# A change to a kernel

A Trainium2 kernel in raw Bass. Each change is traced through the code before it is run; then its result is given, and at the end why.

## The inputs

The reference program's inputs, by name, type and shape:

~~~text
L0_attn_a_hidden_states: float32 [2, 1024, 256]
L0_attn_a_Wq: float32 [256, 256]
L0_attn_a_bq: float32 [256]
L0_attn_a_Wk: float32 [256, 256]
L0_attn_a_bk: float32 [256]
L0_attn_a_Wv: float32 [256, 256]
L0_attn_a_bv: float32 [256]
L0_attn_a_Wo: float32 [256, 256]
L0_attn_a_bo: float32 [256]
L0_attn_b_wq: float32 [256, 256]
L0_attn_b_wk: float32 [256, 64]
L0_attn_b_wv: float32 [256, 64]
L0_attn_b_wo: float32 [256, 256]
L0_ffn_w_gate: float32 [256, 1024]
L0_ffn_w_up: float32 [256, 1024]
L0_ffn_w_down: float32 [1024, 256]
~~~

## The kernel

This version passes the check below. Parts that the changes do not touch are left out, as marked.

~~~python
from contextlib import ExitStack
import concourse.bass as bass
from concourse import mybir
F32 = mybir.dt.float32
BF16 = mybir.dt.bfloat16
ALU = mybir.AluOpType
ACT = mybir.ActivationFunctionType
AX = mybir.AxisListType
P = 128
BATCH, SEQ, D = 2, 1024, 256
TOKENS = BATCH * SEQ
TILES = TOKENS // P
BT = SEQ // P
DK = D // P
HEADS, HD = 32, 8
KV_HEADS = 8
WINDOW = 128
MASK = -10000000000.0
SCALE = 1.0 / float(HD) ** 0.5
EPS = 1e-5
INNER = 1024
BANK = 512
HALF = SEQ // BANK
GH = 4
GPB = HEADS // GH
GROUPS = BATCH * GPB
PARTS = 3
BLOCKS = 6
RUNS = ((0, 3), (3, 2), (5, 1))
ROWS = HD * BLOCKS
PAR = 64
UNITS = HALF * BT
CHUNKS = GH * BT
CPH = CHUNKS // HALF
LAG = 2
TILE_AT = 10
SHIFT = 3
TURN = 5
LEAD = CHUNKS - 2 * SHIFT
PRING = 4
CH = TOKENS // BANK
CT = BANK // P
BAND_AT = 7 * P
AREA = 23552
TWO_ONES = (1.0019378662109375, -1.0058441162109375)
VW = 32
def masked_blocks(unit):
    qh, kt = divmod(unit, BT)
    return [(kind, kt + kind - qh * (BANK // P)) for kind in (0, 1)
            if kt + kind < BT and (kt + kind) // (BANK // P) == qh]
def chunk_of(c):
    qh, r = divmod(c, CPH)
    head, qt = divmod(r, BT // HALF)
    return qh, head, qt
EVENTS = GH * UNITS + 2 * HALF
POOL_BANKS = (6, 0, 1, 7)
def freed_by(a, g):
    return EVENTS * (GROUPS * a + g)
def exp_event(a, g, u, head, ahead=True):
    start = isinstance(g, int) and g == 0 and u < LAG
    return freed_by(a, g) + GH * u + head + start + (u >= LAG) + (u >= BT + LAG) + (u >= TURN) + (
        u >= BT + TURN and ahead)
def turn_event(a, g, qh):
    if qh:
        return freed_by(a, g) + GH * TURN + 1
    if isinstance(g, int) and g == 0:
        return freed_by(a, 0)
    return freed_by(a, g) - EVENTS + GH * (BT + TURN) + 3
def ctx_event(a, g, qh):
    if qh == 0:
        return freed_by(a, g) + GH * (BT + LAG) + 2
    if isinstance(g, int) and g == GROUPS - 1:
        return freed_by(a, GROUPS) - 1
    return freed_by(a, g) + EVENTS + GH * LAG
# ... lines 75 to 78 left out
        last = g == GROUPS - 1
# ... lines 80 to 95 left out
    bank, needs = {}, {}
# ... lines 97 to 105 left out
BANK_OF, NEEDS = share_banks()
MASKED_UNITS = [u for u in range(UNITS) if masked_blocks(u)]
MPG = len(MASKED_UNITS)
def hybrid_kernel(nc, x_in, wq_a, bq_a, wk_a, bk_a, wv_a, bv_a, wo_a, bo_a,
                  wq_b, wk_b, wv_b, wo_b, w_gate, w_up, w_down, out):
    ctx = ExitStack()
    with ctx:
        def sb(name, shape, dt=F32):
            return ctx.enter_context(nc.sbuf_tensor(name, shape, dt))
        def sem(name):
            return ctx.enter_context(nc.semaphore(name))
        def dram(name, shape, dt):
            return nc.dram_tensor(name, shape, dt, kind="Internal").ap()
# ... lines 119 to 123 left out
        ctx_rows = [dram(f"ctx_rows{a}", (GROUPS, GH, VW, SEQ), F32) for a in range(2)]
        inv_rows = [dram(f"inv_rows{a}", (BATCH, HEADS, SEQ), F32) for a in range(2)]
        x = sb("x", [P, TILES, D])
        xn = sb("xn", [P, BT, D])
# ... lines 128 to 138 left out
        wkv_b = [sb(f"wkv_b{i}", [P, DK, KV_HEADS * HD]) for i in range(2)]
        wg = sb("wg", [P, DK, INNER])
        wu = sb("wu", [P, DK, INNER])
        wd = sb("wd", [P, INNER // P, D])
        bqk = sb("bqk", [P, 2, DK])
        bv_rows = sb("bv_rows", [P, D])
# ... lines 145 to 153 left out
        mT = sb("mT", [CPH * PARTS, HALF, P], BF16)
        sums = sb("sums", [P, BATCH, 2 * P])
        isums = sb("isums", [P, BATCH, 2 * P])
        area = sb("area", [P, AREA])
        def carve(at, shape, dt):
            n = 1
            for size in shape:
                n *= size
            end = at + n * (4 if dt == F32 else 2) // 4
            assert end <= AREA, end
            v = area[:, at:end]
            if dt != F32:
                v = v.bitcast(dt)
            names = "abcd"[:len(shape)]
            return v.rearrange("p (" + " ".join(names) + ") -> p " + " ".join(names),
                               **dict(zip(names, shape))), end
# ... lines 170 to 181 left out
        q_max_end = at
        hid, at = carve(0, [2, INNER // P, BANK], F32)
        gated, at = carve(at, [2, BANK], F32)
        mag, at = carve(at, [4, BANK], F32)
# ... lines 186 to 207 left out
        def xn_of(k, c):
            return xn_b if k == 2 and c >= 2 else xn
        psum = ctx.enter_context(nc.psum_tensor("psum", [P, 8, BANK], F32))
# ... lines 211 to 219 left out
        mrow_stored = sem("mrow_stored")
# ... lines 221 to 230 left out
        proj_ready, hi_done, rest_done, mid_done, lo_done = (
            sem(s) for s in ("proj_ready", "hi_done", "rest_done", "mid_done", "lo_done"))
        v_ready, v_done = sem("v_ready"), sem("v_done")
        vaug_ready = sem("vaug_ready")
        max_ready, max_used = sem("max_ready"), sem("max_used")
        split_done, mparts_ready = sem("split_done"), sem("mparts_ready")
        mT_ready, bank_freed = sem("mT_ready"), sem("bank_freed")
        st_ready, masked, pv_done = (sem(s) for s in ("st_ready", "masked", "pv_done"))
        isums_ready, ctxn_ready, o_ready = sem("isums_ready"), sem("ctxn_ready"), sem("o_ready")
        mask_started, max_started = sem("mask_started"), sem("max_started")
        x_biased, x_attended, x_fed = sem("x_biased"), sem("x_attended"), sem("x_fed")
        gate_ready, up_ready, silu_done, hid_done, mag_done, wins_done, tally_done, tally2_done, sparse_done, down_ready = (
            sem(s) for s in ("gate_ready", "up_ready", "silu_done", "hid_done", "mag_done", "wins_done",
                             "tally_done", "tally2_done", "sparse_done", "down_ready"))
        QUARTERS = [
            [(0, 0, P), (1, 0, P), (0, 1, P), (1, 1, P)],
            [(0, 0, P), (1, 0, KV_HEADS * HD), (0, 1, P)],
        ]
        PCH = [2 * len(q) for q in QUARTERS]
        PBASE = [0, BATCH * PCH[0]]
        VCH = [BT // 2, 1]
        VBASE = [0, BATCH * VCH[0]]
        def v_bank(a, b, v):
            if a:
                return 7 if b else 4
            return 4 + v if b == 0 and v < V_EARLY else 6 + v % 2
        ORDER = [[(0, 0), (1, 0), (0, 1), (1, 1), (2, 0), (3, 0), (2, 1), (3, 1)],
                 [(0, 0), (1, 0), (2, 0), (0, 1), (1, 1), (2, 1)]]
        def proj_bank(a, b, i):
            if a == 1 and b == 0:
                return 6 + i % 2
            if a == 1:
                return (0, 1, 2, 0, 1, 0)[i]
            return i % 2 if b else i % 4
        def turned_banks(k, c):
            if k == 2 and c == 3:
                return (0, 1)
            if k % 2 and c == 3:
                return (4, 5)
            return (2, 3) if (k == 2 and c == 2) or (k % 2 and c == 0) else (6, 7)
        O_BANKS = [(2, 3), (4, 5), (6, 7), (6, 7)]
        SD = 16 * len(RUNS)
        NQ = [len(q) for q in QUARTERS]
        QBASE = [0, BATCH * NQ[0]]
        w_a = [[wqkvo[0], wqkvo[1], wqkvo[2], wqkvo[3]], [wqo_b[0], wkv_b[0], wkv_b[1], wqo_b[1]]]
        STACK_DMAS = 64
        V_EARLY = 2
        V_CHUNKS = [(1, 5, CPH + 1, CPH + 3, CPH + 5, CPH + 7), (CPH + 3, CPH + 5, CPH + 7, CPH + 8)]
        V_TILES = BT // len(V_CHUNKS[1])
        P_CHUNKS = [range(0, CPH, 2), range(CPH + 2, CPH + 8, 2)]
        P_FIRST = [0, HALF + 1]
        def in_feed(a, g, c):
            return a == 1 and isinstance(g, int) and g == 0 and c < CPH
        def max_bank(a, g, c):
            return 6 if in_feed(a, g, c) else 2 + 2 * (c % 2)
        def turn_bank(a, g, qh):
            return 6 if in_feed(a, g, CPH * qh) else BANK_OF["turn", g, qh]
        SLOT = [0, 1, 2, 3, 0, 1, 2, 3] + [4, 5, 9, 6, 7, 8]
        def stored(slot, pairs):
            return SD * SLOT[:pairs].count(slot)
        def loads(G, buf):
            return STACK_DMAS // 2 * (G - buf) + STACK_DMAS
        block = ctx.enter_context(nc.Block())
        @block.sync
        def _(sp):
            def load_x(c):
                b, half = divmod(c, HALF)
                sp.dma_start(x[:, c * CT:(c + 1) * CT, :],
                             x_in[b, half * BANK:(half + 1) * BANK].rearrange("(t p) d -> p t d", p=P)
                             ).then_inc(x_loaded[c], 16)
# ... lines 301 to 313 left out
            def load_weights_b():
                for w, src in zip((*wqo_b, *wkv_b), (wq_b, wo_b, wk_b, wv_b)):
                    sp.dma_start(w[:], src.rearrange("(k p) n -> p k n", p=P)).then_inc(w_loaded[1], 16)
            def load_dense_weights():
                for w, src in ((wg, w_gate), (wu, w_up)):
                    sp.dma_start(w[:], src.rearrange("(k p) n -> p k n", p=P)).then_inc(wf_loaded, 16)
                sp.dma_start(wd[:].rearrange("p (h r) n -> p h r n", h=2),
                             w_down.rearrange("(h p r) n -> p h r n", h=2, r=4)).then_inc(wf_loaded, 16)
            def store_rows(a, b, j, lo, hi, done):
# ... lines 323 to 325 left out
                for q_part, (blk, many) in enumerate(RUNS):
# ... lines 327 to 333 left out
                    else:
                        stacks = ((q_stacks, k_stacks), (q_stacks_b, None))[a][w]
                        dst = stacks[g0 + lo // (GH * HD):g0 + hi // (GH * HD), :, :, to, :].rearrange(
                            "g h d k t -> (g h d) k t")
                    sp.dma_start(dst, src).then_inc(done, 16)
            def split_whole(a, b, j):
                sp.wait_ge(lo_done, PBASE[a] + b * PCH[a] + ORDER[a].index((j, 1)) + 1)
            def store_stacks(a, b, quarters):
                for j in quarters:
# ... lines 343 to 358 left out
            def store_first_stacks():
                for j in range(2):
                    split_whole(0, 0, j)
                    store_rows(0, 0, j, 0, GH * HD, lead_stored)
                sp.wait_ge(lead_stored, 2 * SD)
                load_max_stack(0, 0, 0)
                for j in range(2):
                    store_rows(0, 0, j, GH * HD, P, stacks_stored[SLOT[j]])
# ... lines 367 to 381 left out
            def load_st_rows(a, g, buf):
                for par in range(2):
                    lo = PAR * par
                    qs = (q_stacks, q_stacks_b)[a]
                    sp.dma_start(q_st[lo:lo + ROWS, buf, :, :],
                                 qs[g, par::2].rearrange("a d k t -> (d k) a t")).then_inc(st_loaded[buf], 16)
                    if a == 0:
                        sp.dma_start(k_st[lo:lo + ROWS, buf, :, :],
                                     k_stacks[g, par::2].rearrange("a d k t -> (d k) a t")).then_inc(st_loaded[buf], 16)
                    else:
                        sp.dma_start(k_st[lo:lo + ROWS, buf, 0, :],
                                     k_stacks_b[g].rearrange("d k t -> (d k) t")).then_inc(st_loaded[buf], 16)
            def load_max_stack(a, g, buf):
                if not isinstance(g, int) or g >= 2 or a:
                    sp.wait_ge(max_ready, CHUNKS * (GROUPS * a + g - 1))
                load_max_rows(a, g, buf)
            def load_st_stack(a, g, buf):
                if not isinstance(g, int) or g >= 2 or a:
                    sp.wait_ge(st_ready, GH * UNITS * (GROUPS * a + g - 1))
                load_st_rows(a, g, buf)
            def move_max(a, g, buf, qh):
                n = HALF * (GROUPS * a + g) + qh
                sp.wait_ge(bank_freed, turn_event(a, g, qh) + 1)
                if not isinstance(g, int) or n >= 4:
                    sp.wait_ge(mrow_loaded, 32 * (n - 3))
# ... lines 407 to 414 left out
            def store_ctx(a, g, qh):
                sp.wait_ge(bank_freed, ctx_event(a, g, qh) + 1)
                sp.dma_start(ctx_rows[a][g, :, :, qh * BANK:(qh + 1) * BANK], ctx_sb[:, qh, :]).then_inc(ctx_stored, 16)
            def group(a, g, buf, first=False, ahead=2):
                if ahead >= 1:
                    load_st_stack(a, g + 1, 1 - buf)
                else:
                    store_inverses(a, 0)
                if not first:
                    store_ctx(a, g - 1, 1)
                move_max(a, g, buf, 1)
                if ahead == 2:
                    load_max_stack(a, g + 2, buf)
                elif ahead == 1:
                    sp.wait_ge(max_ready, CHUNKS * (GROUPS * a + g + 1))
                    for c in range(HALF):
                        load_ctx(a, c)
                else:
                    sp.wait_ge(max_ready, CHUNKS * GROUPS * (a + 1))
                    sp.wait_ge(inv_stored, 16 * (BATCH * a + 1))
                    for c in range(HALF):
                        load_inv(a, c)
                store_ctx(a, g, 0)
                if ahead >= 1:
                    move_max(a, g + 1, 1 - buf, 0)
            def stored_all(a, batches):
                n = QBASE[a] + batches * NQ[a]
                for i in sorted(set(SLOT[QBASE[a]:n])):
                    sp.wait_ge(stacks_stored[i], stored(i, n))
            def load_sums(a, b):
                sp.dma_start(sums[:, b, :],
                             ctx_rows[a][b * GPB:(b + 1) * GPB, :, HD, :].rearrange(
                                 "g i (s c) -> g i s c", c=2 * P)).then_inc(sums_loaded, 16)
            def store_inverses(a, b):
                sp.wait_ge(isums_ready, BATCH * a + b + 1)
                sp.dma_start(inv_rows[a][b].rearrange("h (s c) -> h s c", c=2 * P),
                             isums[:, b, :]).then_inc(inv_stored, 16)
            def load_ctx(a, c):
                b, qh = divmod(c, HALF)
                for m in range(DK):
                    g0 = b * GPB + m * (GPB // DK)
                    sp.dma_start(ctxn[:, c % 2, m, :],
                                 ctx_rows[a][g0:g0 + GPB // DK, :, 0:HD, qh * BANK:(qh + 1) * BANK]
                                 ).then_inc(ctx_loaded[c % 2], 16)
            def load_inv(a, c):
                b, qh = divmod(c, HALF)
                hs = HEADS // DK
                for m in range(DK):
                    sp.dma_start(inv[:, c % 2, m, :],
                                 inv_rows[a][b, m * hs:(m + 1) * hs, qh * BANK:(qh + 1) * BANK].rearrange(
                                     "h (o t) -> h o t", o=1).to_broadcast((hs, HD, BANK))
                                 ).then_inc(ctx_loaded[c % 2], 16)
            for a in range(2):
# ... lines 468 to 485 left out
                if a == 0:
                    load_weights_b()
                stored_all(a, BATCH)
                with sp.Fori(0, GPB // 2) as i:
                    group(a, 2 * i + 1, 1)
# ... lines 491 to 506 left out
                store_inverses(a, 1)
                sp.wait_ge(inv_stored, 16 * BATCH * (a + 1))
                for c in (HALF, HALF + 1):
                    sp.wait_ge(o_ready, 8 * a + 2 * (c - 1))
# ... lines 511 to 519 left out
        def _(pe):
            def norm_transpose(k, c):
                n = 4 * k + c
                if k == 2 and c == 1:
                    pe.wait_ge(rest_done, PBASE[1] + 3)
                if k == 2 and c == 2:
                    pe.wait_ge(hid_done, 32)
                if k % 2 and c == 3:
                    pe.wait_ge(x_fed, 8 * (k // 2) + 2)
                if k == 2 and c == 3:
                    pe.wait_ge(rest_done, PBASE[1] + PCH[1] + 3)
                for tp in range(2):
                    pe.wait_ge(ln_xn, CT * n + 2 * tp + 2)
                    if 2 * n + tp >= 2:
                        pe.wait_ge(ln_evac, 2 * n + tp - 1)
                    for t in range(2):
                        for d in range(DK):
                            mm = pe.transpose(psum[:, turned_banks(k, c)[tp], (t * DK + d) * P:(t * DK + d + 1) * P],
                                              xn_of(k, c)[:, c % 2 * CT + 2 * tp + t, d * P:(d + 1) * P], ident[:])
                    mm.then_inc(ln_tr, 1)
            def project_half(a, b, i):
                j, half = ORDER[a][i]
                w, m, rows = QUARTERS[a][j]
                n = PBASE[a] + b * PCH[a] + i
                if i == 0:
                    pe.wait_ge(w_loaded[1] if a else wqk_loaded, 64 if a else 32)
                pe.wait_ge(ln_evac, 2 * (4 * 2 * a + HALF * b + half) + 2)
                if a == 1 and b == 1 and i < 3:
                    pe.wait_ge(hid_done, 32)
                else:
                    behind = 4 if a == 0 and b == 0 else 2
                    if n >= behind:
                        pe.wait_ge(rest_done, n - behind + 1)
                for k in range(DK):
                    mm = pe.matmul(psum[0:rows, proj_bank(a, b, i), :], w_a[a][w][:, k, m * P:m * P + rows],
                                   xnT[:, k, b * SEQ + half * BANK:b * SEQ + (half + 1) * BANK],
                                   start=(k == 0), stop=(k == DK - 1))
                mm.then_inc(proj_ready, 1)
            def project_v(a, b, v, tiles=None):
                if a == 1:
                    pe.wait_ge(x_fed, 4 + 4 * b)
                elif b == 0 and v == 0:
                    pe.wait_ge(w_loaded[0], 32)
                elif b == 0 and v == V_EARLY:
                    pe.wait_ge(ln_evac, 8)
                width = (D, KV_HEADS * HD)[a]
                per = BANK // width
                n = VBASE[a] + b * VCH[a] + v
                if n >= 2:
                    pe.wait_ge(v_done, n - 1)
                for t in tiles or range(per):
                    tok = b * SEQ + (v * per + t) * P
                    for k in range(DK):
                        mm = pe.matmul(psum[:, v_bank(a, b, v), t * width:(t + 1) * width], xnT[:, k, tok:tok + P],
                                       w_a[a][2][:, k, :], start=(k == 0), stop=(k == DK - 1))
                if not tiles or tiles[-1] == per - 1:
                    mm.then_inc(v_ready, 1)
            def max_scores(a, g, buf, c):
                qh, head, qt = chunk_of(c)
                tile, n = qh * (BT // HALF) + qt, CHUNKS * (GROUPS * a + g) + c
                if c == 0:
                    pe.wait_ge(max_loaded[buf], loads(GROUPS * a + g, buf))
                    if in_feed(a, g, c):
                        pe.wait_ge(rest_done, PBASE[1] + PCH[1])
                if not isinstance(g, int) or n >= 2:
                    pe.wait_ge(max_used, n if in_feed(a, g, c) else n - 1)
                for half in (1, 0):
                    lo = PAR * half
                    mm = pe.matmul(psum[:, max_bank(a, g, c) + half, :],
                                   q_max[lo:lo + ROWS, buf, head, tile * P:(tile + 1) * P],
                                   k_max_b[lo:lo + ROWS, buf, :] if a else k_max[lo:lo + ROWS, buf, head, :],
                                   start=True, stop=True)
                mm.then_inc(max_ready, 1)
            def take_bank(a, *user):
                if NEEDS[user] is not None:
                    pe.wait_ge(bank_freed, freed_by(a, 0) + NEEDS[user] + 1)
                elif a:
                    pe.wait_ge(bank_freed, freed_by(a, 0))
            def turn_max(a, g, qh):
                n = HALF * (GROUPS * a + g) + qh
                pe.wait_ge(mparts_ready, n + 1)
                take_bank(a, "turn", g, qh)
                bank = psum[:, turn_bank(a, g, qh), :].bitcast(BF16)
                pe.transpose(bank[0:CPH * PARTS, 0:P], mparts[:, qh].rearrange("p a c i -> p (a c i)"),
                             ident_bf[:]).then_inc(mT_ready, 1)
            def scores(a, g, buf, u, head, ahead):
                qh, kt = divmod(u, BT)
                if head == 0 and u == 0:
                    pe.wait_ge(st_loaded[buf], loads(GROUPS * a + g, buf))
                if head == 0 and kt == 0:
                    pe.wait_ge(mrow_loaded, 32 * (HALF * (GROUPS * a + g) + qh + 1))
                take_bank(a, "exp", g, u, head)
                lo = PAR * (head % 2)
                pe.matmul(psum[:, BANK_OF["exp", g, u, head], :],
                          k_st[lo:lo + ROWS + PARTS, buf, 0 if a else head // 2, kt * P:(kt + 1) * P],
                          q_st[lo:lo + ROWS + PARTS, buf, head // 2, qh * BANK:(qh + 1) * BANK],
                          start=True, stop=True).then_inc(st_ready, 1)
            def times_v(a, g, buf, u, part, ahead):
                qh, kt = divmod(u, BT)
                if part == 0:
                    if a == 1 and u in MASKED_UNITS:
                        pe.wait_ge(masked, MPG * g + MASKED_UNITS.index(u) + 1)
                    else:
                        pe.wait_ge(bank_freed, exp_event(a, g, u, GH - 1, ahead) + 1)
                    if u == 0:
                        pe.wait_ge(vaug_ready, GROUPS * a + g + 1)
                    if kt == 0:
                        take_bank(a, "ctx", g, qh)
                cols = slice(part * BANK // 2, (part + 1) * BANK // 2)
                for head in range(GH):
                    mm = pe.matmul(psum[head * VW:(head + 1) * VW, BANK_OF["ctx", g, qh], cols], vaug[:, buf, kt, head, :],
                                   probs[:, u % PRING, head, cols], start=(kt == 0 and part == 0),
                                   stop=(kt == BT - 1), skip_group_check=True)
                if part == 1:
                    mm.then_inc(pv_done, 1)
            def group(a, g, buf, first=False, ahead=True):
                for u in range(UNITS):
                    if u == TURN:
                        turn_max(a, g, 1)
                    if u == BT + TURN and ahead:
                        turn_max(a, g + 1, 0)
                    if not ahead and TILE_AT <= u < TILE_AT + CT:
                        project_tile(a, u - TILE_AT)
                    v = (u - LAG) % UNITS
                    of = (a, g, buf, v) if u >= LAG else (a, g - 1, 1 - buf, v)
                    for step in range(2):
                        scores(a, g, buf, u, 2 * step, ahead)
                        c = LEAD + 2 * u + step
                        if c < CHUNKS:
                            max_scores(a, g, buf, c)
                        elif ahead:
                            max_scores(a, g + 1, 1 - buf, c - CHUNKS)
                        if u < LAG and first:
                            scores(a, g, buf, u, 2 * step + 1, ahead)
                        else:
                            scores(a, g, buf, u, 2 * step + 1, ahead)
                            times_v(*of, step, ahead or u < LAG)
            def project_tile(a, tile):
                c, t = divmod(tile, 4)
                pair = t // 2
                if t == 0:
                    pe.wait_ge(ctxn_ready, 4 * a + c + 1)
                if c == 3 and t % 2 == 0:
                    pe.wait_ge(x_attended, 8 * a + 4 + pair + 1)
                for m in range(DK):
                    mm = pe.matmul(psum[:, O_BANKS[c][pair], t % 2 * D:(t % 2 + 1) * D],
                                   ctxn[:, c % 2, m, t * P:(t + 1) * P], w_a[a][3][:, m, :],
                                   start=(m == 0), stop=(m == DK - 1))
                if t % 2:
                    mm.then_inc(o_ready, 1)
            def project_out(a, c):
                for t in range(4):
                    project_tile(a, 4 * c + t)
            def gate_up(f, c, h, leading=(), rows=range(4)):
                pe.wait_ge(ln_evac, 2 * (4 * (2 * f + 1) + c) + 2)
                for r in rows:
                    n = 32 * f + 8 * c + 4 * h + r
                    cols = slice(h * 4 * P + r, (h + 1) * 4 * P, 4)
                    for w, base, done in ((wg, 0, gate_ready), (wu, 2, up_ready)):
                        if n >= 2:
                            pe.wait_ge(hid_done, n - 1)
                        for k in range(DK):
                            mm = pe.matmul(psum[:, base + r % 2, :], w[:, k, cols],
                                           xnT[:, k, c * BANK:(c + 1) * BANK], start=(k == 0), stop=(k == DK - 1))
                        mm.then_inc(done, 1)
                    if leading:
                        max_scores(1, 0, 0, leading[r])
            def down(f, c, first=0, last=INNER // P - 1, leading=()):
                half = INNER // P // 2
                pe.wait_ge(sparse_done, 8 * f + 2 * c + last // half + 1)
                if f == 0 and c == 2 and first == 0:
                    pe.wait_ge(v_done, VBASE[1] + VCH[1])
                if c == 1:
                    pe.wait_ge(ln_evac, 2 * (4 * (2 * f + 1) + 3) + 2)
                for pair in range(2):
                    if c and first == 0:
                        pe.wait_ge(x_fed, 8 * f + 2 * (c - 1) + pair + 1)
                    for t in range(2):
                        tok = (2 * pair + t) * P
                        to = psum[:, 4 + pair, t * D:(t + 1) * D]
                        for i in range(first, last + 1):
                            mm = pe.matmul(to, hid[:, c % 2, i, tok:tok + P], wd[:, i, :],
                                           start=(i == 0 and (c < 3 or t == 0)), stop=(i == INNER // P - 1),
                                           skip_group_check=(c == 3))
                        if t == 1 and last == INNER // P - 1:
                            mm.then_inc(down_ready, 1)
                        if leading:
                            max_scores(1, 0, 0, leading[2 * pair + t])
            def attend(a):
                if a == 0:
                    pe.wait_ge(rest_done, PCH[0])
                else:
                    pe.wait_ge(ln_evac, 2 * (4 * 2 + 2) + 2)
                    pe.wait_ge(rest_done, PBASE[1] + PCH[1] + 3)
                    pe.wait_ge(x_fed, 8)
                for c in range(CPH * a, LEAD):
                    if a == 1 and c == CPH + 1:
                        norm_transpose(2, 3)
                        turn_max(a, 0, 0)
                    if c in P_CHUNKS[a]:
                        project_half(a, 1, P_FIRST[a] + P_CHUNKS[a].index(c))
                    if c in V_CHUNKS[a]:
                        v = V_CHUNKS[a].index(c)
                        if a:
                            project_v(a, 1, 0, tiles=range(V_TILES * v, V_TILES * (v + 1)))
                        else:
                            project_v(a, *divmod(V_EARLY + v, VCH[0]))
                    if a == 0 and c == 1:
                        pe.wait_ge(v_done, V_EARLY)
                    if a == 0 and c == CPH + 3:
                        pe.wait_ge(rest_done, BATCH * PCH[a])
                        turn_max(a, 0, 0)
                    max_scores(a, 0, 0, c)
                pe.wait_ge(rest_done, PBASE[a] + BATCH * PCH[a])
                pe.wait_ge(v_done, VBASE[a] + BATCH * VCH[a])
                group(a, 0, 0, first=True)
                for i in range(0, (GROUPS - 2) // 2):
                    group(a, 2 * i + 1, 1)
                    group(a, 2 * i + 2, 0)
                group(a, GROUPS - 1, 1, ahead=False)
                for u in range(UNITS - LAG, UNITS):
                    for part in range(2):
                        times_v(a, GROUPS - 1, 1, u, part, False)
            pe.wait_ge(const_ready, 1)
            for c in range(HALF):
                norm_transpose(0, c)
                project_half(0, 0, 2 * c)
                project_half(0, 0, 2 * c + 1)
            norm_transpose(0, 2)
            for i in range(4, PCH[0]):
                project_half(0, 0, i)
            norm_transpose(0, 3)
            for v in range(V_EARLY):
                project_v(0, 0, v)
            for a in range(2):
                attend(a)
# ... lines 756 to 759 left out
                gate_up(a, 0, 0)
                pe.wait_ge(bank_freed, freed_by(a, GROUPS))
                norm_transpose(2 * a + 1, 1)
                gate_up(a, 0, 1)
                pe.wait_ge(ln_evac, 2 * (4 * (2 * a + 1) + 1) + 2)
                project_out(a, 2)
                gate_up(a, 1, 0)
                project_out(a, 3)
                down(a, 0)
                gate_up(a, 1, 1)
                norm_transpose(2 * a + 1, 2)
                norm_transpose(2 * a + 1, 3)
                gate_up(a, 2, 0)
                if a == 0:
                    norm_transpose(2, 0)
                    down(a, 1)
                    for i in range(3):
                        project_half(1, 0, i)
                    gate_up(a, 2, 1, rows=range(3))
                    norm_transpose(2, 1)
                    gate_up(a, 2, 1, rows=range(3, 4))
                    for i in range(3, PCH[1]):
                        project_half(1, 0, i)
                    project_v(1, 0, 0)
                    gate_up(a, 3, 0)
                    down(a, 2, leading=range(0, 4))
                    gate_up(a, 3, 1, leading=range(4, 8))
                    down(a, 3, last=INNER // P // 2 - 1, leading=range(8, 12))
                    norm_transpose(2, 2)
                    for i in range(3):
                        project_half(1, 1, i)
                    down(a, 3, first=INNER // P // 2, leading=range(12, 16))
                else:
                    down(a, 1)
                    gate_up(a, 2, 1)
                    gate_up(a, 3, 0)
                    gate_up(a, 3, 1)
                    down(a, 2)
                    down(a, 3, last=INNER // P // 2 - 1)
                    down(a, 3, first=INNER // P // 2)
        @block.scalar
        def _(act):
            def norm(k, c):
                n, lo = 4 * k + c, c % 2 * CT
                act.wait_ge(ln_mv, n + 1)
                if n == 0:
                    act.wait_ge(const_ready, 1)
                act.activation(std[:, lo:lo + CT], mv[:, lo:lo + CT, 1], ACT.Sqrt, bias=eps[:]).then_inc(ln_sd, 1)
            def copy_transposed(k, c):
                n = 4 * k + c
                for tp in range(2):
                    act.wait_ge(ln_tr, 2 * n + tp + 1)
                    act.copy(xnT[:, :, (c * CT + 2 * tp) * P:(c * CT + 2 * tp + 2) * P].rearrange(
                        "p d (t c) -> p d t c", t=2),
                        psum[:, turned_banks(k, c)[tp], :].rearrange("p (t d c) -> p d t c", t=2, d=DK)
                    ).then_inc(ln_evac, 1)
            def high(a, b, i):
                j, half = ORDER[a][i]
                w, m, rows = QUARTERS[a][j]
                n, s = PBASE[a] + b * PCH[a] + i, QBASE[a] + b * NQ[a] + j
                if SLOT[s] in SLOT[:s] and half == 0:
                    act.wait_ge(stacks_stored[SLOT[s]], stored(SLOT[s], s))
# ... lines 822 to 836 left out
            def middle(a, b, i):
                j, half = ORDER[a][i]
                w, m, rows = QUARTERS[a][j]
                n, s = PBASE[a] + b * PCH[a] + i, QBASE[a] + b * NQ[a] + j
                act.wait_ge(rest_done, n + 1)
                act.copy(parts[SLOT[s]][0:rows, 1, half * BANK:(half + 1) * BANK],
                         resid[a][n % 2][0:rows, :]).then_inc(mid_done, 1)
            def split_step(a, b, i):
                if i < PCH[a]:
                    high(a, b, i)
                if i:
                    middle(a, b, i - 1)
            def exps(a, g, u, ahead, like):
                G = GROUPS * a + g
                if not isinstance(g, int) or UNITS * G + u >= PRING:
                    act.wait_ge(pv_done, UNITS * G + u - PRING + 1)
                for head in range(GH):
                    act.wait_ge(st_ready, GH * (UNITS * G + u) + head + 1)
                    act.activation(probs[:, u % PRING, head, :],
                                   psum[:, BANK_OF["exp", like, u, head], :], ACT.Exp,
                                   scale=SCALE).then_inc(bank_freed, 1)
            def copy_turned(a, g, qh, like):
                n = HALF * (GROUPS * a + g) + qh
                act.wait_ge(mT_ready, n + 1)
                if not isinstance(g, int) or n >= 2:
                    act.wait_ge(mrow_stored, 16 * (n - 1))
                bank = psum[:, turn_bank(a, like, qh), :].bitcast(BF16)
                act.copy(mT[:, qh, :], bank[0:CPH * PARTS, 0:P]).then_inc(bank_freed, 1)
            def copy_ctx(a, g, qh, like):
                n = HALF * (GROUPS * a + g) + qh
                act.wait_ge(pv_done, UNITS * (GROUPS * a + g) + (qh + 1) * BT)
                if not isinstance(g, int) or n >= 2:
                    act.wait_ge(ctx_stored, 16 * (n - 1))
                act.copy(ctx_sb[:, qh, :], psum[:, BANK_OF["ctx", like, qh], :]).then_inc(bank_freed, 1)
            def group(a, g, like, first=False, ahead=True):
                for u in range(UNITS):
                    if u == LAG and not first:
                        copy_ctx(a, g - 1, 1, like - 1)
                    if u == BT + LAG:
                        copy_ctx(a, g, 0, like)
                    if u == TURN:
                        copy_turned(a, g, 1, like)
                    if u == BT + TURN and ahead:
                        copy_turned(a, g + 1, 0, like + 1)
                    if first and a == 0 and 1 <= u <= 2:
                        stacks_out(0, (u + 1,))
                    if first and a == 1 and u == BT:
                        stacks_out(1, range(3))
                    exps(a, g, u, ahead, like)
            def silu_and_size(f, c, h, turned=None):
                if c == 0 and h == 0:
                    act.wait_ge(ctx_stored, 16 * HALF * GROUPS * (f + 1))
# ... lines 889 to 903 left out
            def stacks_out(a, quarters):
                n = QBASE[a] + BATCH * NQ[a]
                for i in sorted(SLOT[n - NQ[a] + j] for j in quarters):
                    act.wait_ge(stacks_stored[i], stored(i, n))
            def attend(a):
                if a == 0:
                    copy_turned(a, 0, 0, 0)
                    stacks_out(0, range(2))
                group(a, 0, 0, first=True)
                with act.Fori(0, (GROUPS - 2) // 2) as i:
                    group(a, 2 * i + 1, 1)
                    group(a, 2 * i + 2, 2)
                group(a, GROUPS - 1, GROUPS - 1, ahead=False)
                norm(2 * a + 1, 0)
                copy_ctx(a, GROUPS - 1, 1, GROUPS - 1)
# ... lines 919 to 976 left out
        def _(dve):
# ... lines 978 to 994 left out
            def scale(k, c):
                n, lo = 4 * k + c, c % 2 * CT
                dve.wait_ge(ln_sd, n + 1)
                if k == 2 and c == 2:
                    dve.wait_ge(stacks_stored[9], SD)
                dve.reciprocal(rstd[:, lo:lo + CT], std[:, lo:lo + CT]).then_inc(ln_rstd, 1)
                dve.wait_ge(ln_rstd, n + 1)
                for t in range(CT):
                    if n >= 2 and t % 2 == 0:
                        dve.wait_ge(ln_tr, 2 * (n - 2) + t // 2 + 1)
                    dve.tensor_scalar(xn_of(k, c)[:, lo + t, :], x[:, c * CT + t, :], mv[:, lo + t, 0:1],
                                      rstd[:, lo + t:lo + t + 1], ALU.subtract, ALU.mult).then_inc(ln_xn, 1)
            def norm(k, c):
                measure(k, c)
                scale(k, c)
            def copy_v(a, b, v):
                dve.wait_ge(v_ready, VBASE[a] + b * VCH[a] + v + 1)
                bank = psum[:, v_bank(a, b, v), :]
                if a == 0:
                    dve.tensor_tensor(
                        vsb[:, b * GPB:(b + 1) * GPB, 2 * v:2 * v + 2, :].rearrange("p g k c -> p k g c"),
                        bank.rearrange("p (k g c) -> p k g c", k=2, g=GPB),
                        bv_rows[:].rearrange("p (o g c) -> p o g c", o=1, g=GPB).to_broadcast((P, 2, GPB, GH * HD)),
                        ALU.add).then_inc(v_done, 1)
                else:
                    dve.tensor_copy(
                        vsb[:, b * GPB:(b + 1) * GPB, :, 0:HD].rearrange("p g k c -> p k g c"),
                        bank.rearrange("p (k g c) -> p k g c", k=BT, g=GPB)).then_inc(v_done, 1)
            def rest(a, b, i):
                j, half = ORDER[a][i]
# ... lines 1025 to 1037 left out
            def low(a, b, i):
                j, half = ORDER[a][i]
                w, m, rows = QUARTERS[a][j]
                n, s = PBASE[a] + b * PCH[a] + i, QBASE[a] + b * NQ[a] + j
                dve.wait_ge(mid_done, n + 1)
                dve.tensor_tensor(parts[SLOT[s]][0:rows, 2, half * BANK:(half + 1) * BANK],
                                  resid[a][n % 2][0:rows, :],
                                  parts[SLOT[s]][0:rows, 1, half * BANK:(half + 1) * BANK],
                                  ALU.subtract).then_inc(lo_done, 1)
            def split_step(a, b, i):
                if i < PCH[a]:
                    rest(a, b, i)
                if i and b == 0:
                    low(a, b, i - 1)
            def maxima(a, g, c):
                qh, head, qt = chunk_of(c)
                r = c % CPH
                G = GROUPS * a + g
# ... lines 1056 to 1070 left out
            def group(a, g):
                for c in range(CHUNKS):
                    maxima(a, g + 1, c)
            def invert_sums(a, b):
                dve.wait_ge(sums_loaded, 16 * (BATCH * a + b + 1))
                dve.reciprocal(isums[:, b, :], sums[:, b, :]).then_inc(isums_ready, 1)
            def divide_ctx(a, c):
                dve.wait_ge(ctx_loaded[c % 2], 64 * (2 * a + c // 2 + 1))
                dve.tensor_tensor(ctxn[:, c % 2], ctxn[:, c % 2], inv[:, c % 2], ALU.mult).then_inc(ctxn_ready, 1)
            def add_attention(a, c):
                for pair in range(2):
                    n = 2 * c + pair
                    dve.wait_ge(o_ready, 8 * a + n + 1)
                    xs = x[:, 2 * n:2 * n + 2, :].rearrange("p t d -> p (t d)")
                    dve.tensor_tensor(xs, psum[:, O_BANKS[c][pair], :], xs, ALU.add).then_inc(x_attended, 1)
            def gated_product(f, c, h, r):
                n = 4 * (8 * f + 2 * c + h) + r
                if c >= 2 and h == 0 and r == 0:
                    dve.wait_ge(down_ready, 8 * f + 2 * (c - 1))
                dve.wait_ge(up_ready, n + 1)
                dve.wait_ge(silu_done, n + 1)
                dve.tensor_tensor(hid[:, c % 2, 4 * h + r, :], psum[:, 2 + r % 2, :], gated[:, r % 2, :],
                                  ALU.mult).then_inc(hid_done, 1)
            def hidden(f, c, h, follower=None, begun=0, leading=(), between=(), splits=(), scaled=()):
                n0 = 8 * f + 2 * c + h
                for r in range(begun, 4):
# ... lines 1097 to 1139 left out
                for i in splits[2:]:
                    split_step(1, 0, i)
            def add_down(f, c, leading=()):
                for pair in range(2):
                    if leading:
                        maxima(1, 0, leading[2 * pair])
                    dve.wait_ge(down_ready, 8 * f + 2 * c + pair + 1)
                    xs = x[:, 4 * c + 2 * pair:4 * c + 2 * pair + 2, :]
                    dve.tensor_tensor(xs, psum[:, 4 + pair, :].rearrange("p (t d) -> p t d", t=2), xs,
                                      ALU.add).then_inc(x_fed, 1)
                    if leading[2 * pair + 1:]:
                        maxima(1, 0, leading[2 * pair + 1])
            def attend(a):
                for c in range(CPH * a, CHUNKS):
                    if a == 0 or c > CPH:
                        maxima(a, 0, c)
                    if c in P_CHUNKS[a] or c - 2 in P_CHUNKS[a]:
                        split_step(a, 1, P_FIRST[a] + (c - P_CHUNKS[a][0]) // 2)
                    if a and c == V_CHUNKS[a][-1]:
                        copy_v(a, 1, 0)
                    if a == 0 and c in V_CHUNKS[a]:
                        copy_v(a, *divmod(V_EARLY + V_CHUNKS[a].index(c), VCH[0]))
                group(a, 0)
                with dve.Fori(0, GPB // 2) as i:
                    group(a, 2 * i + 1)
                    group(a, 2 * i + 2)
                with dve.Fori(GPB // 2, (GROUPS - 2) // 2) as i:
                    group(a, 2 * i + 1)
                    group(a, 2 * i + 2)
                invert_sums(a, 0)
                divide_ctx(a, 0)
                divide_ctx(a, 1)
# ... lines 1172 to 1236 left out
        def _(pool):
# ... lines 1238 to 1245 left out
            def extend_v(a, g, buf):
                G = GROUPS * a + g
                if not isinstance(g, int) or g >= 2:
                    pool.wait_ge(pv_done, UNITS * (G - 1))
                if isinstance(g, int) and g < 2:
                    pool.wait_ge(v_done, VBASE[a] + (g + 1) * VCH[a])
                pool.wait_ge(vaug_set, a + 1)
                src = vsb[:, g, :, 0:(GH * HD, HD)[a]]
# ... lines 1254 to 1258 left out
            def low(a, b, i):
                j, half = ORDER[a][i]
                w, m, rows = QUARTERS[a][j]
                n, s = PBASE[a] + b * PCH[a] + i, QBASE[a] + b * NQ[a] + j
                pool.wait_ge(mid_done, n + 1)
                pool.tensor_tensor(parts[SLOT[s]][0:rows, 2, half * BANK:(half + 1) * BANK],
                                  resid[a][n % 2][0:rows, :],
                                  parts[SLOT[s]][0:rows, 1, half * BANK:(half + 1) * BANK],
                                  ALU.subtract).then_inc(lo_done, 1)
            def split_max(a, g, qh):
                G = GROUPS * a + g
# ... lines 1270 to 1273 left out
                def view(t):
                    return t[:, qh, :].rearrange("p (a i) -> p a i", a=2)
# ... lines 1276 to 1287 left out
            def mask_probs(a, g, u, ahead):
                pool.wait_ge(bank_freed, exp_event(a, g, u, GH - 1, ahead) + 1)
                pool.sem_inc(mask_started, 1)
                for kind, tile in masked_blocks(u):
                    v = probs[:, u % PRING, :, tile * P:(tile + 1) * P]
                    if kind == 0:
                        ins = pool.affine_select(out=v, in_=v, compare_op=ALU.is_ge, fill=0.0, base=0,
                                                 pattern=[[0, GH], [-1, P]], channel_multiplier=1)
                    else:
                        ins = pool.affine_select(out=v, in_=v, compare_op=ALU.is_gt, fill=0.0, base=0,
                                                 pattern=[[0, GH], [1, P]], channel_multiplier=-1)
                ins.then_inc(masked, 1)
            def group(a, g, buf, ahead=True):
                for u in range(UNITS):
                    if u == SHIFT:
                        split_max(a, g, 1)
                    if u == BT + SHIFT and ahead:
                        split_max(a, g + 1, 0)
                    if a == 1 and u in MASKED_UNITS:
                        mask_probs(a, g, u, ahead)
                    if u == 6 and ahead:
                        extend_v(a, g + 1, 1 - buf)
            def make_band():
                pool.memset(band[:], MASK).then_inc(const_step, 1)
                pool.wait_ge(const_step, 2)
                pool.affine_select(out=band[:], in_=band[:], compare_op=ALU.is_ge, fill=0.0, base=WINDOW - BAND_AT,
                                   pattern=[[1, 15 * P]], channel_multiplier=-1).then_inc(const_step, 1)
                pool.wait_ge(const_step, 3)
                pool.affine_select(out=band[:], in_=band[:], compare_op=ALU.is_gt, fill=0.0, base=BAND_AT,
                                   pattern=[[-1, 15 * P]], channel_multiplier=1).then_inc(const_step, 1)
            for a in range(2):
# ... lines 1319 to 1332 left out
                if a == 0:
                    split_max(a, 0, 0)
                    pool.wait_ge(bias_loaded, 64)
                    pool.wait_ge(ln_xn, BATCH * BT)
                    pool.tensor_tensor(x[:], x[:], bo_rows[:].rearrange("p (o d) -> p o d", o=1).to_broadcast(
                        (P, TILES, D)), ALU.add).then_inc(x_biased, 1)
# ... lines 1339 to 1345 left out
_INS = ["L0_attn_a_hidden_states", "L0_attn_a_Wq", "L0_attn_a_bq", "L0_attn_a_Wk", "L0_attn_a_bk", "L0_attn_a_Wv",
        "L0_attn_a_bv", "L0_attn_a_Wo", "L0_attn_a_bo", "L0_attn_b_wq", "L0_attn_b_wk", "L0_attn_b_wv",
        "L0_attn_b_wo", "L0_ffn_w_gate", "L0_ffn_w_up", "L0_ffn_w_down"]
_OUTS = [((2, 1024, 256), "float32")]
def kernel(**inputs):
# ... lines 1351 to 1356 left out
    for name in _INS:
        a = _np.ascontiguousarray(inputs[name])
        arrays[f"in_{name}_dram"] = a
        args.append(nc.dram_tensor(f"in_{name}_dram", a.shape, _mybir.dt.from_np(a.dtype), kind="ExternalInput").ap())
    for i, (shape, dtype) in enumerate(_OUTS):
        dt = _mybir.dt.from_np(_np.dtype(dtype))
        args.append(nc.dram_tensor(f"out_{i}_dram", shape, dt, kind="ExternalOutput").ap())
# ... lines 1364 to 1367 left out
~~~

## The check

Each version is built for the chip and then run in the instruction-level simulator with its race detector on. The run must end, and the outputs must be finite and agree with the reference within bounds. A version can fail by a data race, a semaphore race, a deadlock, NaN or inf, wrong values, a read of memory that it has not written, or a refusal by the build. The simulator fills memory that was never written with NaN and refuses most reads of bytes that still belong to an earlier tile. The race detector takes semaphore waits and drains, with what follows from them, as order. Queue order serves between TensorE's matmuls and transposes, except in the row-tile case below; on another engine it does not order a compute instruction's write after an earlier compute instruction's read, whatever the distance. It also counts as data races, when nothing orders them, two engines on one PSUM bank and 32-partition quadrant, reads included; two matmuls from different row tiles of one tiling mode into one bank and quadrant; and two Pool instructions in which different Q7 cores both read or both write the same 16 partitions, the cores being counted from each operand's start partition. A wait on an engine's compute instruction covers its earlier compute instructions. Most reads of SBUF or PSUM bytes last written under another tensor's name are refused, padding included.

## Change 1, to the kernel above

~~~diff
--- before.py
+++ after.py
@@ -252,7 +252,7 @@
         VBASE = [0, BATCH * VCH[0]]
         def v_bank(a, b, v):
             if a:
-                return 7 if b else 4
+                return 6 if b else 4
             return 4 + v if b == 0 and v < V_EARLY else 6 + v % 2
         ORDER = [[(0, 0), (1, 0), (0, 1), (1, 1), (2, 0), (3, 0), (2, 1), (3, 1)],
                  [(0, 0), (1, 0), (2, 0), (0, 1), (1, 1), (2, 1)]]
@@ -556,6 +556,8 @@
                                    start=(k == 0), stop=(k == DK - 1))
                 mm.then_inc(proj_ready, 1)
             def project_v(a, b, v, tiles=None):
+                if a and b:
+                    pe.wait_ge(bank_freed, turn_event(1, 0, 0) + 1)
                 if a == 1:
                     pe.wait_ge(x_fed, 4 + 4 * b)
                 elif b == 0 and v == 0:
@@ -623,6 +625,8 @@
                         pe.wait_ge(bank_freed, exp_event(a, g, u, GH - 1, ahead) + 1)
                     if u == 0:
                         pe.wait_ge(vaug_ready, GROUPS * a + g + 1)
+                    if u == 0 and a == 1 and g == 0:
+                        pe.wait_ge(v_done, VBASE[a] + BATCH * VCH[a])
                     if kt == 0:
                         take_bank(a, "ctx", g, qh)
                 cols = slice(part * BANK // 2, (part + 1) * BANK // 2)
@@ -703,7 +707,7 @@
                                            skip_group_check=(c == 3))
                         if t == 1 and last == INNER // P - 1:
                             mm.then_inc(down_ready, 1)
-                        if leading:
+                        if leading and leading[2 * pair + t] is not None:
                             max_scores(1, 0, 0, leading[2 * pair + t])
             def attend(a):
                 if a == 0:
@@ -731,7 +735,8 @@
                         turn_max(a, 0, 0)
                     max_scores(a, 0, 0, c)
                 pe.wait_ge(rest_done, PBASE[a] + BATCH * PCH[a])
-                pe.wait_ge(v_done, VBASE[a] + BATCH * VCH[a])
+                if a == 0:
+                    pe.wait_ge(v_done, VBASE[a] + BATCH * VCH[a])
                 group(a, 0, 0, first=True)
                 for i in range(0, (GROUPS - 2) // 2):
                     group(a, 2 * i + 1, 1)
@@ -778,15 +783,18 @@
                     gate_up(a, 2, 1, rows=range(3))
                     norm_transpose(2, 1)
                     gate_up(a, 2, 1, rows=range(3, 4))
-                    for i in range(3, PCH[1]):
+                    for i in range(3, PCH[1] - 1):
                         project_half(1, 0, i)
                     project_v(1, 0, 0)
+                    project_half(1, 0, PCH[1] - 1)
                     gate_up(a, 3, 0)
                     down(a, 2, leading=range(0, 4))
                     gate_up(a, 3, 1, leading=range(4, 8))
-                    down(a, 3, last=INNER // P // 2 - 1, leading=range(8, 12))
+                    down(a, 3, last=INNER // P // 2 - 1, leading=(8, None, 9, 10))
                     norm_transpose(2, 2)
-                    for i in range(3):
+                    project_half(1, 1, 0)
+                    max_scores(1, 0, 0, 11)
+                    for i in range(1, 3):
                         project_half(1, 1, i)
                     down(a, 3, first=INNER // P // 2, leading=range(12, 16))
                 else:
~~~

### Trace

1. The diff, hunk by hunk.
   - `v_bank`: the layer-1, batch-1 V projection moves from PSUM bank 7 to bank 6.
   - `project_v`: for `a and b`, a wait on `bank_freed` at `turn_event(1, 0, 0) + 1`.
   - `times_v`: at `u == 0`, `a == 1`, `g == 0`, a wait on `v_done`.
   - `down`: an entry of `leading` may be None.
   - `attend`: the `v_done` wait before `group(a, 0, 0, first=True)` stays only for `a == 0`.
   - PE main program: `project_half(1, 0, 5)` moves behind `project_v(1, 0, 0)`; max chunk 11 moves from the first half of `down(0, 3)` to just after `project_half(1, 1, 0)`.

2. Constants. UNITS = 16, CHUNKS = 32, CPH = 16, LEAD = 26, EVENTS = 64 + 4 = 68, GROUPS = 16. `freed_by(1, 0)` = 1088, so the new wait is for 1089. VBASE[1] = 8, PBASE[1] = 16, PCH[1] = 6. V_CHUNKS[1] = (19, 21, 23, 24), two tiles each.

3. Who holds bank 6 before the V projection? Feed chunks 0..15 use banks 6 and 7, since `max_bank` gives 6 and adds `half`. Chunk 17 waits `max_used` ≥ 512 + 17 - 1 = 528, which covers maxima 0..15, and precedes c = 19 on PE. The other holder is `turn_max(1, 0, 0)`, issued at c = 17 into bank 6 and read by ScalarE's `copy_turned`, which raises `bank_freed` to 1089. The added wait covers that read. Chunks from 16 on use banks 2..5, and `project_half(1, 1, 3..5)` uses 0, 1, 0. Bank 6 is therefore clear when V tile 0 is written.

4. Can the wait for 1089 be met by another increment? All printed `bank_freed` increments sit on ScalarE. PE already waits for `freed_by(0, GROUPS)` = 1088 before the FFN, and exponentials of group (1, 0) need scores issued later on PE. The 1089th is the turn copy.

5. Can the wait deadlock? PE at c = 19 needs `copy_turned(1, 0, 0)`, whose `mT_ready` was given at c = 17. ScalarE would block if it placed that copy behind `high(1, 1, 4)`, whose matmul is only at c = 20. The call for a = 1 lies in lines left out. The printed `attend` on ScalarE runs `copy_turned(a, 0, 0, 0)` only for a == 0, so for a = 1 it stands before the attend body, among the splits. Its exact place cannot be read; turn_max stands ahead of `project_half(1, 1, 3)` on PE, which matches an early copy. No printed line makes a cycle.

6. Does the removed `v_done` wait leave the next writer of bank 6 unordered against `copy_v`? DVE runs `copy_v(a, 1, 0)` at c = 24 after `maxima(24)`, and `maxima(25)` after that. In `group(1, 0)`, u = 0, PE issues scores head 0, max chunk 26 (waits 537, maxima through 24), head 1, head 2, max chunk 27 (waits `max_used` ≥ 538, maxima through 25), head 3. The 538 wait covers the earlier DVE `copy_v`. So scores from head 3 on are ordered behind it; heads 0 to 2 are not.

7. Which head lands in bank 6 first? `share_banks` is partly left out. POOL_BANKS is (6, 0, 1, 7); `exp_event` adds `start` for group 0, so the turn comes before the first scores, and the turn holds 6. Which head gets 6 depends on the order in which `share_banks` takes its users, and that order is not printed. Head 3 would be ordered by step 6, whereas heads 0 to 2 come ahead of the 538 wait. The allocation itself is unseen, so this closes only if head 3 or a later writer is the first in bank 6. As to bank 7, V no longer touches it.

8. Who else needed `v_done`? `extend_v(1, 0)` waits VBASE[1] + 1 = 9 and `extend_v(1, 1)` waits 10 on Pool; later groups follow. The first `times_v` of group 0 comes at u = LAG = 2 and now waits for 8 + 2 = 10 itself. `copy_v` depends only on `v_ready`, sent at c = 24, so the wait is satisfiable.

9. `project_v(1, 0, 0)` before `project_half(1, 0, 5)`. V reads xnT of both halves of batch 0. `project_half(1, 0, 3)` is still ahead and waits `ln_evac` for half 1. The V wait `x_fed` ≥ 4 is add_down of chunks 0 and 1, which norm (2, 1) already needed. V uses bank 4; half 5 uses bank 7 and waits `rest_done` ≥ 20, i.e. i through 3. Those rests need only matmuls already issued. If DVE has `rest` 5 before `copy_v`, both inputs still arrive; neither PE instruction waits for `copy_v` of this V. Chunk 0 of the max still waits `rest_done` ≥ 22 before banks 6 and 7. No cycle.

10. `down(0, 3)` with (8, None, 9, 10): index `2 * pair + t` runs 0..3, index 1 is skipped, and the tuple is truthy. Chunks remain ascending: 8, 9, 10, then 11, then 12..15. Each in-feed chunk waits for all earlier maxima, so banks 6 and 7 stay safe.

11. Does moving chunk 11 block? `norm_transpose(2, 2)` needs `ln_xn` from `scale(2, 2)` and `hid_done` ≥ 32; `project_half(1, 1, 0)` needs `ln_evac` of (2, 2) and `hid_done` 32. If DVE has `maxima(1, 0, 11)` ahead of `scale(2, 2)`, it waits on `max_ready` of chunk 11 while PE waits on `ln_xn`: a deadlock. DVE's order stands in the left-out parts of `hidden` and of the main program, with arguments such as `leading`, `between`, `scaled`. No printed line fixes it. PE does not wait on `rest(1, 1, 0)` before chunk 11. `turned_banks(2, 2)` is (2, 3) and the half uses bank 0, both away from 6 and 7.

12. Operand legality is untouched: V in bank 6 is [P, 512] fp32, 8 tiles of 64 columns, one bank as the PSUM rule of the Trainium skill asks. Each tile's group opens and closes before the next tile, so `start` clearing the bank's written-bits leaves earlier data intact.

13. Weighing. No certain fault appears in the printed lines. The riskiest access is the first score into bank 6 after V, closed by the `max_used` 538 wait of chunk 27 if head 3 is that score. The residual risks are a deadlock at chunk 11 or at the 1089 wait through unseen engine order. The forecast is a pass.

Verdict before the run: it passes the check (chance of passing: 69 in 100).

### Result

The version passed the check.

## Why change 1 passed

A near version failed with a data race:

~~~text
PsumBankConflict: PSUM bank conflict (core 0): PE WRITE(psum) and the earlier Activation READ(psum) both use PSUM bank 6, partitions 0-31, and nothing orders them: the earlier instruction is Activation instruction #1238 and engine PE is only synchronized with Activation instructions through #1237.
Prior Instruction I-15819 : ACT TensorCopy wait:S[mrow_stored]>=496 out=[dt.bfloat16@mT_set:[[256, 48], [1, 128]]] in=[dt.bfloat16@psum_set+6144:[[8192, 48], [1, 128]]]  update:S[bank_freed]++1
[cut]
~~~

From that version to this one:

~~~diff
--- before.py
+++ after.py
@@ -557,4 +557,6 @@
                 mm.then_inc(proj_ready, 1)
             def project_v(a, b, v, tiles=None):
+                if a and b:
+                    pe.wait_ge(bank_freed, turn_event(1, 0, 0) + 1)
                 if a == 1:
                     pe.wait_ge(x_fed, 4 + 4 * b)
~~~

`v_bank` now returns 6 for layer 1, batch 1. Bank 6 also holds `turn_max(1, 0, 0)`, because `turn_bank` gives 6 when `in_feed` holds. PE issues that transpose at c == 17 and V tile 0 at c == 19. ScalarE reads the bank between them in `copy_turned`.

PE queue order orders the two PE writes, but not ScalarE's read. The maxima wait of chunk 17 covers VectorE's reads but not this copy. The line that orders the read is `pe.wait_ge(bank_freed, turn_event(1, 0, 0) + 1)`: 68 × 16 = 1088, plus 1 is 1089, the increment carried by that copy.

The near version lacks this line. Its message names Activation #1238, waiting `S[mrow_stored]>=496`. This is `16 * (n - 1)` with n = 32, so the read is `copy_turned(1, 0, 0)`. Its source `psum_set+6144` is bank 6 at 1024 bf16 per bank. PE was synchronized only through #1237, one instruction short. The printed part of the message does not name the PE write; in the printed `attend`, the first PE write to bank 6 after that transpose is the V matmul.

The deciding rule, from the message and the Trainium skill's PSUM page, is that two engines on one bank and quadrant need an order. In the kernel before the change, V used bank 7, so this pair did not meet.

On a chip. No chip run of this version is shown, and a pass in the simulator leaves that open.

The trace in hindsight. The forecast was right. No step that bears on the verdict is found false. Step 4 only misplaces a wait: `pe.wait_ge(bank_freed, freed_by(a, GROUPS))` is printed after `gate_up(a, 0, 0)`, inside the FFN and not before it, though still ahead of the layer-1 attend. Step 3 decided it: it names the `copy_turned` read of bank 6 and the added wait that covers it, exactly the pair in the near version's message. Step 13 nevertheless ranked another access as riskiest, the first score after V. Step 7 left the head-to-bank allocation open, since `share_banks` is partly left out. Steps 5 and 11 rested on unseen ScalarE and VectorE order. The pass settles these for the simulator: no deadlock at the wait for 1089 or at chunk 11, and no reported conflict when scores reuse bank 6. Which head takes bank 6 first remains unprinted.

To carry over. When a matmul output moves to another PSUM bank, list every engine that still reads that bank and find a PE wait that covers each read, directly or through another engine; here the wait of chunk 17 on VectorE's maxima does not cover ScalarE's copy.
